# A change to a kernel

A Trainium2 kernel in raw Bass. Each change is traced through the code before it is run; then its result is given, and at the end why.

## The inputs

The reference program's inputs, by name, type and shape:

~~~text
L0_attn_x: float32 [8, 512, 128]
L0_attn_gamma: float32 [128]
L0_attn_beta: float32 [128]
L0_attn_w_ih: float32 [768, 128]
L0_attn_w_hh: float32 [768, 256]
L0_attn_b_ih: float32 [768]
L0_attn_b_hh: float32 [768]
L0_attn_w_out: float32 [128, 256]
L0_attn_b_out: float32 [128]
L0_ffn_gate_W: float32 [8, 128]
L0_ffn_gate_b: float32 [8]
L0_ffn_wi_W: float32 [512, 128]
L0_ffn_wi_b: float32 [512]
L0_ffn_wo_W: float32 [128, 512]
L0_ffn_wo_b: float32 [128]
L0_ffn_lora_A: float32 [8, 4, 128]
L0_ffn_lora_B: float32 [8, 512, 4]
L1_attn_W_in: float32 [1040, 128]
L1_attn_b_in: float32 [1040]
L1_attn_in_ln_w: float32 [128]
L1_attn_in_ln_b: float32 [128]
L1_attn_W_out: float32 [128, 256]
L1_attn_out_ln_w: float32 [128]
L1_attn_out_ln_b: float32 [128]
L1_attn_smear_factor: float32 [16]
L1_attn_log_scale: float32 [16]
L1_ffn_w_gate: int32 [384, 128]
L1_ffn_w_up: int32 [384, 128]
L1_ffn_w_down: int32 [128, 384]
~~~

## The kernel

This version passes the check below. Parts that the changes do not touch are left out, as marked.

~~~python
from contextlib import ExitStack
import concourse.bass as bass
from concourse import mybir
F32 = mybir.dt.float32
BF16 = mybir.dt.bfloat16
FP16 = mybir.dt.float16
I32 = mybir.dt.int32
U32 = mybir.dt.uint32
ALU = mybir.AluOpType
ACT = mybir.ActivationFunctionType
AX = mybir.AxisListType
P = 128
B, S, D = 8, 512, 128
NT = S // P
H = 256
HC = H // P
F, E, R = 512, 8, 4
# ... lines 18 to 24 left out
U = 4
NSTEP = HC * B
GS = P // B
NG = S // GS
class Signal:
    def __init__(self, sem, per=1, credit=0):
        self.sem, self.per, self.credit = sem, per, credit
    def value(self, eng, b, k=None):
        v = b * self.per + (self.credit + (self.per if k is None else k))
        return v if isinstance(v, int) else eng.snap(v)
    def before(self, eng, b):
        return self.value(eng, b, 0)
def build(nc, x_d, gamma_d, beta_d, w_ih_d, w_hh_d, b_ih_d, b_hh_d, w_out_d, b_out_d,
# ... lines 38 to 41 left out
    with top:
        def sb(ctx, name, shape, dt=F32):
            return ctx.enter_context(nc.sbuf_tensor(name, shape, dt))
# ... lines 45 to 76 left out
        kscale = sb(top, "kscale", [P, 4])
        S_gru = kscale[:, 2:3]
        PS = top.enter_context(nc.psum_tensor("PS", [P, 8, 512], F32))
# ... lines 80 to 84 left out
        def signal(name, per=1, credit=0):
            return Signal(top.enter_context(nc.semaphore(name)), per, credit)
# ... lines 87 to 89 left out
        def hold(eng, sem, value):
            eng.wait_ge(sem, value)
            eng.sem_inc(passed, 1)
        def x_moments(dve, s_t, m, st, mv, kept):
            with dve.Fori(0, NT) as k:
                for b in range(B):
                    dve.bn_stats(s_t[:, b, :], X[:, bass.ds(dve.snap(k * B + b), 1), :].rearrange("p o d -> p (o d)")).then_inc(st.sem, 1)
# ... lines 97 to 100 left out
                dve.tensor_scalar(MV[:, bass.ds(dve.snap(k * B), B), :], m[:, :, :], 1.0, None, ALU.mult).then_inc(kept.sem, 1)
# ... lines 102 to 117 left out
        W1 = sb(gru_scope, "W1", [P, HC, 3 * H], FP16)
        W2 = sb(gru_scope, "W2", [P, HC, 3 * H], FP16)
# ... lines 120 to 153 left out
        def load_x(eng, t, first, last, done):
            eng.dma_start(XM[t * B:(t + 1) * B, first:last, :], x_by_step[t][:, first:last, :]).then_inc(done.sem, 16)
        ctx = ExitStack()
        with ctx:
# ... lines 158 to 181 left out
            kept_n = Signal(reduced.sem, 1, 3)
            sc_v = signal("scale_step_v")
# ... lines 184 to 257 left out
            def _(pe):
# ... lines 259 to 274 left out
                pe.wait_ge(sc_v.sem, 5)
# ... lines 276 to 285 left out
            def _(act):
# ... lines 287 to 295 left out
                act.wait_ge(consts.sem, 2)
                act.activation(warm[:, :], half[:, 0:1], ACT.Tanh).then_inc(warmed.sem, 1)
                for i in range(2):
                    act.wait_ge(turned.sem, i + 1)
                    act.activation(whhT[:, i, 0:2 * H], PS[:, i, :], ACT.Copy, scale=0.5).then_inc(kept.sem, 1)
                act.wait_ge(loads_gb.sem, 64)
                for i, (first, last) in enumerate(((0, 4), (4, 6))):
# ... lines 303 to 309 stand in the diff
                act.activation(flat(W1), flat(whhT), ACT.Copy, scale=S_gru).then_inc(high_w.sem, 1)
                act.wait_ge(kept_a.sem, 2)
                act.activation(V1[:, :], wihT[:, :], ACT.Copy, scale=S_gru).then_inc(high_w.sem, 1)
                act.wait_ge(yT_ps.sem, 1)
                act.activation(Y1[:, 0:P], PS[:, 0, 0:P], ACT.Copy).then_inc(y_high.sem, 1)
                act.wait_ge(bias_ps.sem, 1)
                act.wait_ge(consts.sem, 13)
                act.activation(brow[0:3, :], PS[0:3, 7, :].bitcast(BF16), ACT.Copy).then_inc(bias_in.sem, 1)
            @block.vector
            def _(dve):
# ... lines 320 to 327 left out
                dve.tensor_scalar(whhT[:, :, 2 * H:], PS[:, 2, :].rearrange("p (k n) -> p k n", k=HC), 0.25, None,
# ... lines 329 to 336 left out
                dve.tensor_reduce(mrow[:, :], PS[0:1, 5, 0:3 * P].rearrange("p (k n) -> p k n", k=3), AX.X, ALU.max).then_inc(sc_v.sem, 1)
                dve.wait_ge(sc_v.sem, 1)
                dve.tensor_tensor(mrow[:, 1:2], mrow[:, 1:2], mrow[:, 2:3], ALU.mult).then_inc(sc_v.sem, 1)
                dve.wait_ge(sc_v.sem, 2)
                dve.scalar_tensor_tensor(mrow[:, 0:1], mrow[:, 0:1], 0.5, mrow[:, 1:2], ALU.mult, ALU.max).then_inc(sc_v.sem, 1)
                dve.wait_ge(sc_v.sem, 3)
                dve.tensor_scalar(mrow[:, 0:1], mrow[:, 0:1], 2.0 ** -60, None, ALU.max).then_inc(sc_v.sem, 1)
                dve.wait_ge(sc_v.sem, 4)
                dve.tensor_scalar(mrow[:, 0:1].bitcast(I32), mrow[:, 0:1].bitcast(I32), 0x7f800000, None,
                                  ALU.bitwise_and).then_inc(sc_v.sem, 1)
                dve.tensor_tensor(wb[:, :, :], s_ih[:, :, :], bet[:, :].unsqueeze(1).to_broadcast([P, 6, D]), ALU.mult).then_inc(bias_v.sem, 1)
# ... lines 348 to 354 stand in the diff
                    dve.tensor_scalar(dst[:, :], XM[:, j, :], MG[:, j, 0:1], MG[:, j, 3:4],
                                      ALU.subtract, ALU.mult).then_inc(y_ready.sem, 1)
                dve.wait_ge(bias_v.sem, 1)
                dve.tensor_reduce(wbs[:, :], wb[:, :, :], AX.X, ALU.add).then_inc(bias_v.sem, 1)
                dve.wait_ge(bias_v.sem, 2)
                dve.tensor_tensor(bih[:, :], bih[:, :], wbs[:, :], ALU.add).then_inc(bias_v.sem, 1)
# ... lines 361 to 369 left out
                dve.tensor_tensor(BR[:, :], BC[:, :], BP[:, :, 0], ALU.subtract).then_inc(bias_v.sem, 1)
# ... lines 371 to 373 left out
                dve.tensor_tensor(BP[:, :, 2], BR[:, :], BP[:, :, 1], ALU.subtract).then_inc(bias_v.sem, 1)
                dve.wait_ge(high_w.sem, 1)
                dve.scalar_tensor_tensor(flat(W2), flat(whhT), S_gru, flat(W1), ALU.mult, ALU.subtract).then_inc(low_w.sem, 1)
                dve.wait_ge(high_w.sem, 2)
                dve.scalar_tensor_tensor(V2[:, :], wihT[:, :], S_gru, V1[:, :], ALU.mult, ALU.subtract).then_inc(low_w.sem, 1)
                dve.wait_ge(y_high.sem, 1)
                dve.tensor_tensor(Y2[:, 0:P], PS[:, 0, 0:P], Y1[:, 0:P], ALU.subtract).then_inc(y_low.sem, 1)
        SLOTS = GS
        RG = 3
        LAG = 2
        ctx = ExitStack()
        with ctx:
            STx = sb(ctx, "STx", [P, 6])
            rtx = sb(ctx, "rtx", [P, 1, 2])
# ... lines 388 to 407 stand in the diff
            x_back = Signal(loads_x.sem, 16, 32 * GS)
            x_rstd = Signal(rstd.sem, 3, 3)
            yn = Signal(y_ready.sem, 1, 2)
            y_ps = Signal(yT_ps.sem, 1, 1)
            y_hi = Signal(y_high.sem, 1, 1)
            y_lo = Signal(y_low.sem, 1, 1)
            x_kept = signal("x_moments_kept")
            x_done = signal("x_rows_ready")
            batch_ps = Signal(turned.sem, 1, 5)
            batch_in = Signal(kept.sem, 1, 2)
            casts = Signal(bias_v.sem, 1, 11)
# ... lines 419 to 425 stand in the diff
            hn_tr = signal("hn_ps_and_tr")
# ... lines 427 to 433 stand in the diff
            g_ready = signal("g_ready")
            g2_ready = signal("g2_ready")
            X0 = sb(ctx, "X0", [P, D])
            X0b = sb(ctx, "X0b", [P, D])
            T = sb(ctx, "T", [P, D])
            N1 = sb(ctx, "N1", [P, D])
            XF = sb(ctx, "XF", [P, D])
            XH = sb(ctx, "XH", [P, P], FP16)
            XL = sb(ctx, "XL", [P, P], FP16)
# ... lines 443 to 446 left out
            LA = sb(ctx, "LA", [P, 3, E * R], FP16)
            ML = sb(ctx, "ML", [P, 3, E * R], FP16)
            LAT = sb(ctx, "LAT", [P, P], FP16)
            IH = sb(ctx, "IH", [P, FC, P], FP16)
            IL = sb(ctx, "IL", [P, FC, P], FP16)
            OU = [sb(ctx, f"OU{i}", [P, HC, D], FP16) for i in range(2)]
            GA = [sb(ctx, f"GA{i}", [P, E + E * R], FP16) for i in range(2)]
            WI = [sb(ctx, f"WI{i}", [P, F], FP16) for i in range(2)]
            DN = [sb(ctx, f"DN{i}", [P, FC, D], FP16) for i in range(2)]
            LB = sb(ctx, "LB", [P, F], FP16)
            wibs = sb(ctx, "wibs", [P, FC])
            wibq = sb(ctx, "wibq", [P, FC])
            wibp = sb(ctx, "wibp", [P, FC, 3], FP16)
# ... lines 460 to 496 left out
            rows96 = Signal(loads_x0.sem, 1, 16 * GS)
# ... lines 498 to 500 left out
            ilow = Signal(loads_gb.sem, 3, 64)
            xl = Signal(loads_ih.sem, 1, 16)
            fsc = Signal(consts.sem, 1, 14)
            fps = Signal(bias_ps.sem, 1, 1)
            fhi = Signal(bias_in.sem, 1, 1)
            flo = Signal(loads_hh.sem, 1, 16)
            dn = signal("ffn_out_ps")
            t2 = signal("ffn_sum_ready")
            n2 = signal("n2_ready")
            def schedule(eng, steps, inputs, early, late, prepare):
                def value(v):
                    return v if isinstance(v, int) else eng.snap(v)
                def group(j, ring):
                    first = value(j * GS)
# ... lines 515 to 559 left out
            def _(sp):
# ... lines 561 to 588 left out
                for u in range(NG):
                    sp.wait_ge(x_done.sem, u + 1)
                    k, first = u // (NG // NT), (u % (NG // NT)) * GS
# ... lines 592 to 595 left out
            def _(pool):
                def scale(u, i):
# ... lines 598 to 615 left out
                def late(u, s):
                    if s == 13:
                        scale(u, 2)
                    if s == 14:
                        hold(pool, rs[2].sem, rs[2].value(pool, u))
                        pool.tensor_scalar(N2[:, :], T2[:, :], sets[2][1][:, 0:1], sets[2][3][:, 0:1],
                                           ALU.subtract, ALU.mult).then_inc(n2.sem, 1)
                        hold(pool, n2.sem, n2.value(pool, u))
# ... lines 624 to 631 left out
            def _(pe):
                gates = {"r": (pR, 0), "z": (pZ, 1), "n": (pN, 2)}
                by_g1 = [(mc, kc, W) for mc in range(HC) for kc in range(HC) for W in (W1, W2)]
                tiles = [(mc, kc) for mc in range(HC) for kc in range(HC)]
                def product(gate, p, k, state, mc, kc, W, part):
                    bank, g = gates[gate]
                    w = (HC * g + mc) * P
                    at = (mc * U + k) * B
                    return pe.matmul(bank[:, p, at:at + B], W[:, kc, w:w + P], state[:, kc, :, part],
                                     start=False, stop=True, skip_group_check=True)
                def candidate_w2(p, k, state, mc, kc):
                    w = (HC * 2 + mc) * P
                    return pe.matmul(candidate(p)[:, k, mc, :, 1:4:2], W2[:, kc, w:w + P],
                                     state[:, kc, :, HIGH].unsqueeze(2).to_broadcast([P, B, 2]),
                                     start=False, stop=True, skip_group_check=True)
                def candidate_w1(p, k, state, mc, kc):
                    w = (HC * 2 + mc) * P
                    return pe.matmul(candidate(p)[:, k, mc, :, :].rearrange("p b (o i) -> p b o i", o=2), W1[:, kc, w:w + P],
                                     state[:, kc, :, LOW:HIGH + 1].unsqueeze(2).to_broadcast([P, B, 2, 2]),
                                     start=False, stop=True, skip_group_check=True)
                def inject(gates_at, p, rows, start):
                    for bank, which, bias, chunk in gates_at:
                        for mc in range(HC):
                            if which is None:
                                o = bank[:, p, mc * U * B:(mc + 1) * U * B]
                            else:
                                o = candidate(p)[:, :, mc, :, which].rearrange("p u b i -> p u (b i)")
                            if bias is not None:
                                n = 2 * U * B if which == HIGHS else U * B
                                pe.matmul(o, brow[:, (bias + mc) * P:(bias + mc + 1) * P],
                                          ones3[:, 0:n] if which is None else ones3[:, 0:n].rearrange("p (u n) -> p u n", u=U),
                                          start=start and mc == 0, stop=False, skip_group_check=True)
                            if chunk is not None:
                                w = slice((chunk + mc) * P, (chunk + mc + 1) * P)
                                for V, Y in ((V1, Y1), (V2, Y1), (V1, Y2)):
                                    y = Y[:, rows]
                                    pe.matmul(o, V[:, w], y if which is None else y.rearrange("p (u b) -> p u b", u=U),
                                              start=False, stop=False, skip_group_check=True)
                        start = False
                HIGHS, THIRD = slice(1, 4, 2), slice(2, 3)
                r_in = [(pR, None, 0, 0)]
                z_in = [(pZ, None, 2, 2)]
                n_in = [(pN, HIGHS, 4, None), (pN, THIRD, 6, None)]
                xn_in = [(pN, THIRD, None, 4)]
                for at, start in ((r_in, True), (z_in, True), (n_in, True), (xn_in, False)):
                    inject(at, 0, slice(0, U * B), start)
# ... lines 678 to 689 stand in the diff
                    last.then_inc(r_ps.sem, 1)
# ... lines 691 to 700 stand in the diff
                def inputs(j, s):
                    if s == 0:
                        pe.wait_ge(yn.sem, yn.value(pe, j, 0))
                        if not isinstance(j, int) or j > LAG:
                            pe.wait_ge(lg.sem, lg.value(pe, j - 1 - LAG))
                        pe.transpose(p_yT, YNp[:, :], ident[:, :]).then_inc(y_ps.sem, 1)
                    if s == 2:
                        pe.wait_ge(y_lo.sem, y_lo.value(pe, j))
                TERMS = ((0, 0), (0, 1), (1, 0))
                def early(u, s, ring):
                    first = isinstance(u, int) and u == 0
                    if s in (2, 3):
                        c = s - 2
                        if c == 0:
                            pe.wait_ge(states_kept.sem, GS * (u + 1) if isinstance(u, int) else pe.snap(u * GS + GS))
                            if not first:
                                pe.wait_ge(lg.sem, lg.before(pe, u))
                        for h, w in TERMS:
                            last = pe.matmul(p_gy, GB[:, ring, 1 - h, c, :, :].rearrange("p t b -> p (t b)"), OU[w][:, c, :],
# ... lines 720 to 724 left out
                    if s == 10:
                        if not first:
# ... lines 727 to 729 left out
                    if s == 12:
                        pe.wait_ge(xl.sem, xl.value(pe, u))
                        if not first:
# ... lines 733 to 772 left out
                def prepare(a):
# ... lines 774 to 802 left out
                    if a == 30:
                        pe.wait_ge(batch_in.sem, batch_in.value(pe, 0, 7))
                        pe.wait_ge(fsc.sem, fsc.value(pe, 0, 23))
                        rows = PS[0:3, 7, 2 * P:].bitcast(FP16)
# ... lines 807 to 814 left out
                    if a == 4 * GS + 13:
                        pe.wait_ge(wsc.sem, wsc.value(pe, 0, 1))
                        pe.transpose(PS[0:1, 7, 0:P], wmax[:, :], ident[:, :]).then_inc(wsc_ps.sem, 1)
                    if a == 4 * GS + 15:
                        pe.wait_ge(wsc.sem, wsc.value(pe, 0, 2))
                    if a == 5 * GS + 13:
                        pe.wait_ge(wsc.sem, wsc.value(pe, 0, 4))
                        pe.matmul(PS[:, 7, P:P + 1], onesr[:, :], wrow[:, :], start=True, stop=True).then_inc(wsc_ps.sem, 1)
                    if a == 5 * GS + 15:
                        pe.wait_ge(wsc.sem, wsc.value(pe, 0, 6))
                    if a == 6 * GS + 13:
                        pe.wait_ge(hv.sem, hv.value(pe, 0, 3))
                        pe.matmul(PS[:, 7, 0:6], sel8[:, :], hs8[:, :], start=True, stop=True).then_inc(hv_ps.sem, 1)
                    if a == 6 * GS + 15:
                        pe.wait_ge(hv.sem, hv.value(pe, 0, 4))
                schedule(pe, steps, inputs, early, late, prepare)
            @block.scalar
            def _(act):
# ... lines 833 to 859 stand in the diff
                    if s == 0:
                        act.wait_ge(y_ps.sem, y_ps.value(act, j))
                        act.activation(Y1[:, columns(act, j * P + P, P)], p_yT, ACT.Copy).then_inc(y_hi.sem, 1)
                def early(u, s, ring):
                    if s == 10:
                        if not (isinstance(u, int) and u == 0):
# ... lines 866 to 877 left out
                def prepare(a):
                    turned_now = turn_at(a)
                    if turned_now and turned_now[2]:
# ... lines 881 to 887 left out
                        act.activation(dst, src, ACT.Copy, scale=f).then_inc(batch_in.sem, 1)
                    flat3 = lambda w: w[:, :, :].rearrange("p c n -> p (c n)")
                    part = lambda dst, src, f=1.0: act.activation(dst, src, ACT.Copy, scale=f).then_inc(fhi.sem, 1)
                    if a == 22:
                        act.wait_ge(fsc.sem, fsc.value(act, 0, 17))
                        part(flat3(OU[0]), flat3(woutT), fS[:, 0:1])
                        part(GA[0][:, :], gaT[:, :], fS[:, 1:2])
                    if a == 23:
                        part(WI[0][:, :], wiT[:, :], fS[:, 3:4])
                    if a == 25:
                        part(flat3(DN[0]), flat3(woT), fS[:, 2:3])
                    if a == 26:
                        act.wait_ge(fsc.sem, fsc.value(act, 0, 18))
                        part(LB[0:E * R, :], lbT[:, :], fS[0:E * R, 4:5])
                    if a == 27:
                        part(LB[2 * E * R:3 * E * R, :], lbT[:, :], fS[0:E * R, 4:5])
                    if a == 30:
                        act.wait_ge(fps.sem, fps.value(act, 0, 4))
                        act.wait_ge(rows96.sem, rows96.value(act, 0, 2))
                        part(LB[3 * E * R:3 * E * R + 3, :], PS[0:3, 7, 2 * P:].bitcast(FP16))
                    if a == 6 * GS + 1:
                        act.wait_ge(loads_late.sem, 16 * N_LATE)
                        act.activation(hs8[:, 4:6], hs8[:, 2:4], ACT.Exp, scale=-2.0).then_inc(hexp.sem, 1)
                    if a == 6 * GS + 2:
                        act.wait_ge(hexp.sem, hexp.value(act, 0, 1))
                        act.activation(hs8[:, 2:4], hs8[:, 0:2], ACT.Exp, scale=-1.0).then_inc(hexp.sem, 1)
                    if a == 6 * GS + 3:
                        act.wait_ge(hexp.sem, hexp.value(act, 0, 2))
                        act.activation(hs8[:, 0:2], hs8[:, 0:2], ACT.Exp).then_inc(hexp.sem, 1)
                    if a == 7 * GS + 3:
                        act.wait_ge(wsc.sem, wsc.value(act, 0, 8))
                        act.activation(WH[:, :], wguT[:, :], ACT.Copy, scale=W_UP).then_inc(wsplit.sem, 1)
                schedule(act, steps, inputs, early, late, prepare)
# ... lines 921 to 938 stand in the diff
                    n2 = (first + (s + 1)) * 2 if isinstance(first, int) else dve.snap(first * 2 + 2 * (s + 1))
# ... lines 940 to 959 stand in the diff
                    s_t, m, _, _ = sets[i]
                    hold(dve, st[i].sem, st[i].value(dve, u))
                    dve.bn_aggr(m[:, :], s_t[:, :]).then_inc(mv[i].sem, 1)
                def normal(u, i, dst, src, done):
                    _, m, _, r_s = sets[i]
                    dve.wait_ge(rs[i].sem, rs[i].value(dve, u))
                    dve.tensor_scalar(dst[:, :], src, m[:, 0:1], r_s[:, 0:1], ALU.subtract, ALU.mult).then_inc(done.sem, 1)
                def inputs(j, s):
                    if s == 0:
                        dve.wait_ge(y_hi.sem, y_hi.value(dve, j))
                        at = columns(dve, j * P + P, P)
                        dve.tensor_tensor(Y2[:, at], p_yT, Y1[:, at], ALU.subtract).then_inc(y_lo.sem, 1)
                    if s == 1:
                        if j + 2 in (X_FIRST, X_NEXT):
                            dve.wait_ge(loads_x.sem, loads_x.before(dve, GS if j + 2 == X_FIRST else 2 * GS))
                        dve.bn_stats(STx[:, :], rows_of(j + 2 if isinstance(j, int) else dve.snap(j + 2))).then_inc(x_stats.sem, 1)
# ... lines 976 to 978 left out
                    if s == 5:
                        dve.wait_ge(x_rstd.sem, x_rstd.value(dve, j))
                        at = columns(dve, j + 2, 1)
                        dve.tensor_scalar(YNp[:, :], XM[:, at, :].rearrange("p o d -> p (o d)"),
                                          mx4[:, 0, 0:1], mx4[:, 0, 3:4], ALU.subtract, ALU.mult).then_inc(yn.sem, 1)
                        dve.tensor_scalar(MG[:, at, :].rearrange("p o k -> p (o k)"), mx4[:, 0, :], 1.0, None,
                                          ALU.mult).then_inc(x_kept.sem, 1)
                def early(u, s, ring):
                    if s == 2:
                        dve.tensor_scalar(X0[:, :], rows_of(u), MG[:, group_at(u), 0:1].rearrange("p o k -> p (o k)"),
                                          MG[:, group_at(u), 2:3].rearrange("p o k -> p (o k)"),
                                          ALU.subtract, ALU.mult).then_inc(x0.sem, 1)
# ... lines 991 to 1009 left out
                    if s == 11:
                        dve.wait_ge(xfT.sem, xfT.value(dve, u))
                        dve.tensor_tensor(XL[:, :], p_xfT, XH[:, :], ALU.subtract).then_inc(xl.sem, 1)
# ... lines 1013 to 1020 left out
                    if s == 14:
# ... lines 1022 to 1026 left out
                        dve.scalar_tensor_tensor(LA[:, 2, :], p_ga[:, E:], LORA_IN, LA[:, 0, :], ALU.mult, ALU.subtract).then_inc(lg.sem, 1)
# ... lines 1028 to 1034 left out
                def late(u, s):
                    if 7 <= s <= 9:
                        c = (slice(0, 1), slice(1, 3), slice(3, 4))[s - 7]
                        dve.wait_ge(inter.sem, inter.value(dve, u))
                        dve.scalar_tensor_tensor(IL[:, c, :], p_base.rearrange("p (c n) -> p c n", c=FC)[:, c, :], 0.0, IH[:, c, :],
                                                 ALU.max, ALU.subtract).then_inc(ilow.sem, 1)
                    if s == 11:
                        if not (isinstance(u, int) and u == 0):
                            dve.wait_ge(n2.sem, n2.before(dve, u))
# ... lines 1044 to 1050 left out
                def prepare(a):
# ... lines 1052 to 1054 left out
                    low = lambda dst, src, f, high: dve.scalar_tensor_tensor(dst, src, f, high, ALU.mult, ALU.subtract).then_inc(flo.sem, 1)
# ... lines 1056 to 1111 left out
                    if a == 25:
# ... lines 1113 to 1115 left out
                        dve.tensor_tensor(wibq[:, :], wibs[:, :], wibp[:, :, 0], ALU.subtract).then_inc(fsc.sem, 1)
# ... lines 1117 to 1122 left out
                    if a == 28:
# ... lines 1124 to 1126 left out
                        dve.tensor_tensor(wibp[:, :, 2], wibq[:, :], wibp[:, :, 1], ALU.subtract).then_inc(fsc.sem, 1)
                    if a == 3 * GS + 10:
                        dve.wait_ge(batch_in.sem, batch_in.value(dve, 0, 11))
                        dve.tensor_reduce(wmax[:, :], wguT[:, :], AX.X, ALU.max, apply_absolute_value=True).then_inc(wsc.sem, 1)
                    if a == 4 * GS + 14:
                        dve.wait_ge(wsc_ps.sem, wsc_ps.value(dve, 0, 1))
                        dve.tensor_reduce(wrow[:, :], PS[0:1, 7, 0:P], AX.X, ALU.max).then_inc(wsc.sem, 1)
                    if a == 5 * GS + 5:
                        dve.wait_ge(wsc.sem, wsc.value(dve, 0, 2))
                        dve.tensor_scalar(wrow[:, :], wrow[:, :], 1.0, None, ALU.max).then_inc(wsc.sem, 1)
                    if a == 5 * GS + 10:
                        dve.wait_ge(wsc.sem, wsc.value(dve, 0, 3))
                        dve.tensor_scalar(wrow[:, :].bitcast(I32), wrow[:, :].bitcast(I32), 0x7f800000, None,
                                          ALU.bitwise_and).then_inc(wsc.sem, 1)
                    if a == 5 * GS + 14:
                        dve.wait_ge(wsc_ps.sem, wsc_ps.value(dve, 0, 2))
                        dve.tensor_scalar(wk[:, 0:1], PS[:, 7, P:P + 1], 2.0 ** -14, None, ALU.mult).then_inc(wsc.sem, 1)
                        dve.tensor_scalar(TANH_K, PS[:, 7, P:P + 1], 0.5 * 2.0 ** -14 / (127.0 * XSCALE), None, ALU.mult).then_inc(wsc.sem, 1)
                    if a == 6 * GS + 5:
                        dve.wait_ge(wsc.sem, wsc.value(dve, 0, 6))
                        dve.reciprocal(W_UP, wk[:, 0:1]).then_inc(wsc.sem, 1)
                        dve.scalar_tensor_tensor(DOWN_K, TANH_K, 4.0, TANH_K, ALU.mult, ALU.mult).then_inc(wsc.sem, 1)
# ... lines 1149 to 1157 left out
                    if a in (7 * GS + 5, 7 * GS + 10):
                        half_w = slice(0, HID) if a == 7 * GS + 5 else slice(HID, 2 * HID)
                        dve.wait_ge(wsplit.sem, wsplit.value(dve, 0, 1))
                        dve.wait_ge(wsc.sem, wsc.value(dve, 0, 8))
                        dve.scalar_tensor_tensor(WL[:, half_w], wguT[:, half_w], W_UP, WH[:, half_w], ALU.mult, ALU.subtract).then_inc(wsplit.sem, 1)
# ... lines 1163 to 1176 left out
        ctx = ExitStack()
        with ctx:
# ... lines 1179 to 1205 left out
            QA = sb(ctx, "QA", [P, NT, 4, 32], BF16)
# ... lines 1207 to 1249 left out
            first_in = [signal("first_stacks_in", 16 * 14), Signal(x_done.sem, 16 * 12, NG)]
# ... lines 1251 to 1285 left out
            n2 = signal("a_n2_ready", NT)
# ... lines 1287 to 1374 left out
            def _(sp):
                def project(b, p):
# ... lines 1377 to 1393 left out
                    if not (isinstance(b, int) and b < 2):
                        sp.wait_ge(e_ps.sem, sp.snap(b * (NI * NG4) - NI * NG4))
                    sp.dma_start(KS[96:KF, p, :, :], one(ad[at]).rearrange("(h r) n -> r h n", r=6)).then_inc(stack_in[p].sem, 16)
                    for heads, done in ((slice(0, 8), stack_in[p]), (slice(8, HEADS), late_in[p])):
                        for r, part in enumerate((0, 0, 0, 1, 1, 2)):
                            sp.dma_start(QS[r * DH:(r + 1) * DH, p, heads, :], head_rows(qd, part)[:, heads, :]).then_inc(done.sem, 16)
                        for r, part in enumerate((0, 1, 2, 0, 1, 0)):
                            sp.dma_start(KS[r * DH:(r + 1) * DH, p, heads, :], head_rows(kd, part)[:, heads, :]).then_inc(done.sem, 16)
                def project_first():
# ... lines 1403 to 1405 left out
                    def back(dst, dram, order, heads, done):
                        for r, part in enumerate(order):
                            sp.dma_start(dst[r * DH:(r + 1) * DH, 0, heads, :],
                                         dram[0][part].rearrange("(h d) n -> d h n", d=DH)[:, heads, :]).then_inc(done.sem, 16)
# ... lines 1410 to 1430 left out
                for p, done in ((0, first_in[0]), (1, stack_in[1])):
                    sp.dma_start(QS[96:KM, p, :, :], onesb[:, :].unsqueeze(1).to_broadcast([KM - 96, HEADS, S])).then_inc(done.sem, 16)
# ... lines 1433 to 1442 left out
            def _(pool):
# ... lines 1444 to 1448 left out
                def split(b, i):
# ... lines 1450 to 1462 left out
                    pool.tensor_tensor(RES[:, :], src[:, c, :], dst[:, c, 0, :], ALU.subtract).then_inc(parts.sem, 1)
# ... lines 1464 to 1466 left out
                    pool.tensor_tensor(dst[:, c, 2, :], RES[:, :], dst[:, c, 1, :], ALU.subtract).then_inc(parts.sem, 1)
# ... lines 1468 to 1489 left out
                def scale(b, i):
# ... lines 1491 to 1493 left out
                def output(b, p, i):
# ... lines 1495 to 1500 left out
                    if i == 36:
                        pool.wait_ge(n1.sem, n1.value(pool, b))
                        pool.tensor_tensor(N1[:, :, :], N1[:, :, :], olw[:, :].unsqueeze(1).to_broadcast([P, NT, D]), ALU.mult).then_inc(n1w.sem, 1)
                        pool.wait_ge(n1w.sem, n1w.value(pool, b, 1))
                        pool.tensor_tensor(N1[:, :, :], N1[:, :, :], olb[:, :].unsqueeze(1).to_broadcast([P, NT, D]), ALU.add).then_inc(n1w.sem, 1)
                    if i == 40:
                        scale(b, 1)
                    if i == 43:
                        hold(pool, n2.sem, n2.value(pool, b))
# ... lines 1510 to 1532 left out
                def max_parts(b, p, g, k):
                    part = lambda r: QA[:, :, :, r].rearrange("p t i -> p i t")
                    mx = MX[:, g % 2, :, :]
                    if k == 1:
# ... lines 1537 to 1539 left out
                        pool.tensor_copy(part(3), mx).then_inc(qa.sem, 1)
                        pool.wait_ge(qa.sem, qa.value(pool, b, 5 * g + 1))
                        pool.tensor_tensor(MR[:, :, :], mx, part(3), ALU.subtract).then_inc(qa.sem, 1)
                        pool.wait_ge(qa.sem, qa.value(pool, b, 5 * g + 2))
                        pool.tensor_copy(part(4), MR[:, :, :]).then_inc(qa.sem, 1)
                        pool.wait_ge(qa.sem, qa.value(pool, b, 5 * g + 3))
                        pool.tensor_tensor(part(5), MR[:, :, :], part(4), ALU.subtract).then_inc(qa.sem, 2)
# ... lines 1547 to 1566 left out
            def _(pe):
                def project_qk(b, p, i):
                    first = isinstance(b, int) and b == 0
# ... lines 1570 to 1613 left out
                def product(b, c, bank):
                    pe.matmul(PS[:, bank, :], winT[:, c * P:(c + 1) * P], XT[:, b, :], start=True, stop=True).then_inc(qk_ps.sem, 1)
# ... lines 1616 to 1852 left out
            def _(act):
                act.activation(warm[:, :], half[:, 0:1], ACT.Tanh).then_inc(warmed.sem, 1)
                act.wait_ge(acon2.sem, 2)
                def project_qk(b, p, i):
                    first = isinstance(b, int) and b == 0
                    if i == 4:
                        act.wait_ge(xnT_ps.sem, xnT_ps.value(act, b))
                        act.activation(XT[:, p, :], p_b, ACT.Identity, scale=ilw[:, 0:1], bias=ilb[:, 0:1]).then_inc(xnT.sem, 1)
# ... lines 1861 to 1872 left out
                    if i == 8:
                        act.wait_ge(yb.sem, yb.value(act, b))
                        act.activation(SG[:, :, :], YB[:, :, :], ACT.Tanh, scale=0.5).then_inc(th.sem, 1)
# ... lines 1876 to 1880 left out
                def turned(b, bank):
                    act.wait_ge(xnT_ps.sem, xnT_ps.value(act, b))
                    act.activation(XT[:, b, :], PS[:, bank, :], ACT.Identity, scale=ilw[:, 0:1], bias=ilb[:, 0:1]).then_inc(xnT.sem, 1)
                def queries(b, c, bank):
# ... lines 1885 to 1887 left out
                    act.activation(QF[:, c, :], PS[:, bank, :], ACT.Identity, scale=qsc[:, 4 + c:5 + c], bias=bqs[:, c:c + 1]).then_inc(qk.sem, 1)
                def keys(b, c, bank):
# ... lines 1890 to 1892 left out
                    act.activation(KK[:, c, :], PS[:, bank, :], ACT.Identity, scale=qsc[:, c:c + 1], bias=bks[:, c:c + 1]).then_inc(kk1.sem, 1)
                    act.activation(KF_[:, c, :], PS[:, bank, :], ACT.Identity, bias=bqk[:, 2 + c:3 + c]).then_inc(qk.sem, 1)
                def smear_gate(b):
                    act.wait_ge(yb.sem, yb.value(act, b))
                    act.activation(SG[:, :, :], YB[:, :, :], ACT.Tanh, scale=0.5).then_inc(th.sem, 1)
# ... lines 1898 to 1918 left out
                def project_v(b, p, i, before):
                    for t in {30: (0,), 32: (1,), 34: (2,), 36: (3,)}.get(i, ()):
                        act.wait_ge(vp_ps.sem, vp_ps.value(act, b, t + 1))
                        act.activation(VV[:, p, t, :, 0:DH], PS[:, 7 - t % 2, 0:DE].rearrange("p (h d) -> p h d", d=DH), ACT.Copy).then_inc(vv.sem, 1)
                        act.activation(TH[:, t % 2, :], PS[:, 7 - t % 2, DE:], ACT.Tanh, scale=0.5).then_inc(pth.sem, 1)
# ... lines 1924 to 1966 left out
                def gate(b, c):
# ... lines 1968 to 1971 left out
                    act.activation(TG[:, k % 2, :], p_gu[:, k % 2, 0, :], ACT.Tanh, scale=TANH_K).then_inc(tg.sem, 1)
                def keep_down(b):
# ... lines 1974 to 1976 left out
                    act.activation(DT, p_dn, ACT.Identity, scale=DOWN_K).then_inc(dt.sem, 1)
# ... lines 1978 to 2012 left out
            def _(dve):
# ... lines 2014 to 2021 left out
                def value_bias(steps):
                    for n in steps:
# ... lines 2024 to 2027 left out
                        if n == 1:
                            dve.tensor_tensor(bvr[:, 0, :], bvpy[:, 0:2 * DE], bvp[:, 0, :], ALU.subtract).then_inc(bv.sem, 1)
# ... lines 2030 to 2310 left out
~~~

## The check

Each version is built for the chip and then run in the instruction-level simulator with its race detector on. The run must end, and the outputs must be finite and agree with the reference within bounds. A version can fail by a data race, a semaphore race, a deadlock, NaN or inf, wrong values, a read of memory that it has not written, or a refusal by the build. The simulator fills memory that was never written with NaN and refuses most reads of bytes that still belong to an earlier tile. The race detector takes semaphore waits and drains, with what follows from them, as order. Queue order serves between TensorE's matmuls and transposes, except in the row-tile case below; on another engine it does not order a compute instruction's write after an earlier compute instruction's read, whatever the distance. It also counts as data races, when nothing orders them, two engines on one PSUM bank and 32-partition quadrant, reads included; two matmuls from different row tiles of one tiling mode into one bank and quadrant; and two Pool instructions in which different Q7 cores both read or both write the same 16 partitions, the cores being counted from each operand's start partition. A wait on an engine's compute instruction covers its earlier compute instructions. Most reads of SBUF or PSUM bytes last written under another tensor's name are refused, padding included.

## Change 1, to the kernel above

~~~diff
--- before.py
+++ after.py
@@ -303,7 +303,7 @@
                     act.wait_ge(turned.sem, 4 + i)
                     act.activation(wihT[:, first * P:last * P], PS[:, 3 + i, 0:(last - first) * P], ACT.Copy,
                                    scale=gam[:, 0:1]).then_inc(kept_a.sem, 1)
-                act.wait_ge(sc_v.sem, 8)
+                act.wait_ge(sc_v.sem, 9)
                 act.wait_ge(kept_n.sem, 4)
                 act.wait_ge(kept.sem, 2)
                 flat = lambda w: w[:, :, :].rearrange("p a b -> p (a b)")
@@ -348,7 +348,8 @@
                 dve.wait_ge(sc_p.sem, 2)
                 dve.tensor_scalar(kscale[:, 0:1], PS[:, 6, 0:1], 2.0 ** -15, None, ALU.mult).then_inc(sc_v.sem, 1)
                 dve.tensor_scalar(kscale[:, 1:2], PS[:, 6, 0:1], 2.0 ** -14, None, ALU.mult).then_inc(sc_v.sem, 1)
-                dve.wait_ge(sc_v.sem, 7)
+                dve.tensor_scalar(kscale[:, 3:4], PS[:, 6, 0:1], -2.0 ** -15, None, ALU.mult).then_inc(sc_v.sem, 1)
+                dve.wait_ge(sc_v.sem, 8)
                 dve.reciprocal(kscale[:, 2:3], kscale[:, 1:2]).then_inc(sc_v.sem, 1)
                 dve.wait_ge(rstd.sem, 3)
                 for j, dst in enumerate((YN, YNp)):
@@ -388,20 +389,23 @@
             mx4 = sb(ctx, "mx4", [P, 1, 4])
             wmax = sb(ctx, "wmax", [P, 1])
             wrow = sb(ctx, "wrow", [1, 1])
-            HR = sb(ctx, "HR", [P, NSTEP, 4])
-            GQ = sb(ctx, "GQ", [P, HC, B, 4], FP16)
+            HR = sb(ctx, "HR", [P, NSTEP, 3])
+            GQ = sb(ctx, "GQ", [P, 2, HC, B, 3], FP16)
             GB = sb(ctx, "GB", [P, RG, 2, HC, GS, B], FP16)
             RQ = sb(ctx, "RQ", [P, NSTEP, 4])
-            ZQ = sb(ctx, "ZQ", [P, NSTEP, 4])
-            NQ = sb(ctx, "NQ", [P, NSTEP, 4])
-            v_ = sb(ctx, "v_", [P, NSTEP, 4])
-            LOW, HIGH = 2, 3
+            ZT = sb(ctx, "ZT", [P, NSTEP, 3])
+            HG = sb(ctx, "HG", [P, NSTEP])
+            LOW, HIGH = 1, 2
             warm = sb(ctx, "warm2", [P, 1])
             pR = PS[:, 0:2, :]
             pZ = PS[:, 2:4, :]
             pN = PS[:, 4:6, :]
             def candidate(p):
                 return pN[:, p, 0:4 * U * NSTEP].rearrange("p (u c b i) -> p u c b i", u=U, c=HC, i=4)
+            def v_of(p):
+                return pN[:, p, 4 * U * NSTEP:4 * U * NSTEP + 4 * NSTEP]
+            def n_of(p):
+                return pN[:, p, 4 * U * NSTEP + 4 * NSTEP:4 * U * NSTEP + 7 * NSTEP]
             hr_start = signal("hr_start")
             x_stats = Signal(stats.sem, 1, 2)
             x_aggr = Signal(aggr.sem, 1, 2)
@@ -419,7 +423,7 @@
             hexp = Signal(kept_a.sem, 1, 2)
             hv = Signal(reduced.sem, 1, 4)
             hv_ps = Signal(high_w.sem, 1, 2)
-            wsc = Signal(sc_v.sem, 1, 8)
+            wsc = Signal(sc_v.sem, 1, 9)
             wsc_ps = Signal(sc_p.sem, 1, 2)
             wsplit = Signal(low_w.sem, 1, 2)
             r_ps = signal("r_ps")
@@ -427,7 +431,7 @@
             z_ps = signal("z_ps")
             tz_ready = signal("tz_ready")
             v_ready = signal("v_ready")
-            n_ready = signal("n_ready")
+            n_and_old = signal("candidate_and_old_part_ready")
             half_ready = signal("half_state_ready")
             states_kept = signal("states_kept")
             g1_ready = signal("g1_ready")
@@ -678,12 +682,14 @@
                 def steps(first, s, ring):
                     p, k = s // U % 2, s % U
                     n = first + (s + 1) if isinstance(first, int) else pe.snap(first + (s + 1))
-                    state = GQ
+                    state = GQ[:, 1 - s % 2, :, :, :]
                     pe.wait_ge(g1_ready.sem, n)
                     for w in by_g1:
                         product("r", p, k, state, *w, HIGH)
                     for w in tiles:
                         candidate_w2(p, k, state, *w)
+                    for w in tiles[:2]:
+                        product("z", p, k, state, *w, W2, HIGH)
                     pe.wait_ge(g2_ready.sem, n)
                     for w in tiles:
                         last = product("r", p, k, state, *w, W1, LOW)
@@ -691,10 +697,11 @@
                     for w in tiles:
                         last = candidate_w1(p, k, state, *w)
                     last.then_inc(hn_tr.sem, 1)
-                    for w in by_g1:
-                        product("z", p, k, state, *w, HIGH)
-                    for w in tiles:
-                        last = product("z", p, k, state, *w, W1, LOW)
+                    for w in tiles[2:]:
+                        product("z", p, k, state, *w, W2, HIGH)
+                    for part in (HIGH, LOW):
+                        for w in tiles:
+                            last = product("z", p, k, state, *w, W1, part)
                     last.then_inc(z_ps.sem, 1)
                     rows = columns(pe, first * B + (s // U + 1) * (U * B), U * B)
                     inject((r_in, z_in, n_in, xn_in)[k], 1 - p, rows, k < 3)
@@ -833,27 +840,31 @@
                 act.activation(warm[:, :], half[:, 0:1], ACT.Tanh).then_inc(warmed.sem, 1)
                 gate_scale = act.alloc_register("gate_scale")
                 n_scale = act.alloc_register("n_scale")
+                minus_scale = act.alloc_register("minus_scale")
                 act.load(gate_scale, kscale[0:1, 0:1].bitcast(I32))
                 act.load(n_scale, kscale[0:1, 1:2].bitcast(I32))
+                act.load(minus_scale, kscale[0:1, 3:4].bitcast(I32))
                 def keep(n, ring, s):
                     act.wait_ge(g2_ready.sem, n + 1)
-                    act.activation(GB[:, ring, :, :, s, :].rearrange("p i c b -> p c b i"), GQ[:, :, :, LOW:HIGH + 1],
+                    act.activation(GB[:, ring, :, :, s, :].rearrange("p i c b -> p c b i"), GQ[:, s % 2, :, :, LOW:HIGH + 1],
                                    ACT.Copy).then_inc(states_kept.sem, 1)
                 def steps(first, s, ring):
                     p, k = s // U % 2, s % U
                     n = first + (s + 1) if isinstance(first, int) else act.snap(first + (s + 1))
                     now = lambda bank: bank[:, p, 0:U * NSTEP].rearrange("p (c u b) -> p c u b", c=HC, u=U)[:, :, k, :]
-                    third = lambda x: x[:, :, 2].rearrange("p (c b) -> p c b", c=HC)
+                    member = lambda x, i: x[:, :, i].rearrange("p (c b) -> p c b", c=HC)
                     if isinstance(first, int) and first == 0 and s == 0:
-                        act.wait_ge(hr_start.sem, 6)
+                        act.wait_ge(hr_start.sem, 5)
                     act.wait_ge(r_ps.sem, n)
-                    act.activation(third(RQ), now(pR), ACT.Tanh, scale=gate_scale).then_inc(hn_tr.sem, 1)
+                    act.activation(member(RQ, 2), now(pR), ACT.Tanh, scale=gate_scale).then_inc(hn_tr.sem, 1)
+                    act.wait_ge(z_ps.sem, n)
+                    act.activation(member(ZT, 1), now(pZ), ACT.Tanh, scale=minus_scale).then_inc(tz_ready.sem, 1)
+                    act.wait_ge(v_ready.sem, n)
+                    act.activation(n_of(p).rearrange("p (n i) -> p n i", i=3)[:, :, 0:2],
+                                   v_of(p).rearrange("p (n i) -> p n i", i=4)[:, :, 3:4].to_broadcast([P, NSTEP, 2]),
+                                   ACT.Tanh, scale=n_scale).then_inc(n_and_old.sem, 1)
                     if not (isinstance(first, int) and first + s == 0):
                         keep(first + s, *((ring, s - 1) if s else ((ring - 1) % RG, GS - 1)))
-                    act.wait_ge(z_ps.sem, n)
-                    act.activation(third(ZQ), now(pZ), ACT.Tanh, scale=gate_scale).then_inc(tz_ready.sem, 1)
-                    act.wait_ge(v_ready.sem, n)
-                    act.activation(NQ[:, :, 1:4:2], v_[:, :, 3:4].to_broadcast([P, NSTEP, 2]), ACT.Tanh, scale=n_scale).then_inc(n_ready.sem, 1)
                     if isinstance(first, int) and first + s == S - 1:
                         keep(S, ring, s)
                 def inputs(j, s):
@@ -921,18 +932,18 @@
             @block.vector
             def _(dve):
                 dve.memset(RQ[:, :, :], 1.0).then_inc(hr_start.sem, 1)
-                dve.memset(ZQ[:, :, :], 1.0).then_inc(hr_start.sem, 1)
-                dve.memset(NQ[:, :, :], 0.0).then_inc(hr_start.sem, 1)
-                dve.memset(GQ[:, :, :, HIGH], 0.0).then_inc(g1_ready.sem, 1)
-                dve.memset(GQ[:, :, :, LOW], 0.0).then_inc(g2_ready.sem, 1)
+                dve.memset(ZT[:, :, :], 1.0).then_inc(hr_start.sem, 1)
+                dve.memset(HG[:, :], 0.0).then_inc(half_ready.sem, 1)
+                dve.memset(GQ[:, 1, :, :, :], 0.0).then_inc(hr_start.sem, 1)
                 dve.wait_ge(hr_start.sem, 3)
+                dve.sem_inc(g1_ready.sem, 1)
+                dve.sem_inc(g2_ready.sem, 1)
                 dve.memset(RQ[:, :, 0], 0.0).then_inc(hr_start.sem, 1)
-                dve.memset(ZQ[:, :, 0], 0.0).then_inc(hr_start.sem, 1)
-                dve.memset(ZQ[:, :, 3], -1.0).then_inc(hr_start.sem, 1)
+                dve.memset(ZT[:, :, 0], 0.0).then_inc(hr_start.sem, 1)
                 dve.memset(fmx[:, :], 0.0).then_inc(fsc.sem, 1)
                 dve.memset(LAT[3 * E * R:, :], 1.0).then_inc(rows96.sem, 1)
                 dve.memset(LB[3 * E * R:, :], 0.0).then_inc(rows96.sem, 1)
-                dve.wait_ge(hr_start.sem, 6)
+                dve.wait_ge(hr_start.sem, 5)
                 def steps(first, s, ring):
                     p, k = s // U % 2, s % U
                     n = first + (s + 1) if isinstance(first, int) else dve.snap(first + (s + 1))
@@ -940,20 +951,22 @@
                     by_chunk = lambda x: x.rearrange("p (c b) -> p c b", c=HC)
                     one_row = lambda x: x.rearrange("p n i -> p (n i)")
                     hn_and_xn = candidate(p)[:, k, :, :, :].rearrange("p c b i -> p (c b i)")
+                    states = GQ[:, s % 2, :, :, :]
                     dve.wait_ge(hn_tr.sem, n2)
-                    dve.tensor_tensor_scan(one_row(v_[:, :, :]), one_row(RQ[:, :, :]), hn_and_xn, 0.0,
+                    dve.tensor_tensor_scan(v_of(p), one_row(RQ[:, :, :]), hn_and_xn, 0.0,
                                            ALU.mult, ALU.add).then_inc(v_ready.sem, 1)
-                    if not (isinstance(first, int) and first == 0 and s == 0):
-                        dve.wait_ge(half_ready.sem, n - 1 if isinstance(first, int) else dve.snap(first + s))
                     dve.wait_ge(tz_ready.sem, n)
-                    dve.wait_ge(n_ready.sem, n)
-                    dve.tensor_tensor_scan(GQ[:, :, :, :].rearrange("p c b i -> p (c b i)"), one_row(ZQ[:, :, :]), one_row(NQ[:, :, :]), 0.0,
+                    dve.wait_ge(half_ready.sem, n)
+                    dve.scalar_tensor_tensor(n_of(p).rearrange("p (n i) -> p n i", i=3)[:, :, 2], ZT[:, :, 1], 1.0, HG[:, :],
+                                             ALU.subtract, ALU.mult).then_inc(n_and_old.sem, 1)
+                    dve.wait_ge(n_and_old.sem, n2)
+                    dve.tensor_tensor_scan(states.rearrange("p c b i -> p (c b i)"), one_row(ZT[:, :, :]), n_of(p), 0.0,
                                            ALU.mult, ALU.add).then_inc(g1_ready.sem, 1)
-                    dve.tensor_tensor_scan(one_row(HR[:, :, :]), one_row(ZQ[:, :, :]), one_row(NQ[:, :, :]), 0.0,
+                    dve.tensor_tensor_scan(one_row(HR[:, :, :]), one_row(ZT[:, :, :]), n_of(p), 0.0,
                                            ALU.mult, ALU.add).then_inc(g_ready.sem, 1)
                     dve.wait_ge(g_ready.sem, n)
-                    dve.tensor_tensor(GQ[:, :, :, LOW], by_chunk(HR[:, :, 3]), GQ[:, :, :, HIGH], ALU.subtract).then_inc(g2_ready.sem, 1)
-                    dve.tensor_scalar(NQ[:, :, 0:3:2], HR[:, :, 3:4].to_broadcast([P, NSTEP, 2]), -0.5, None, ALU.mult).then_inc(half_ready.sem, 1)
+                    dve.tensor_tensor(states[:, :, :, LOW], by_chunk(HR[:, :, 2]), states[:, :, :, HIGH], ALU.subtract).then_inc(g2_ready.sem, 1)
+                    dve.tensor_scalar(HG[:, :], HR[:, :, 2], -0.5, None, ALU.mult).then_inc(half_ready.sem, 1)
                 def stats(u, i, src):
                     dve.bn_stats(sets[i][0][:, :], src).then_inc(st[i].sem, 1)
                 def aggregate(u, i):
~~~

### Trace

1. Hunks in order.
   - ACT's wait on `sc_v` goes from 8 to 9.
   - DVE gains a write of `kscale[:, 3:4]`, and its wait before the reciprocal goes from 7 to 8.
   - `HR` shrinks to 3 members. `GQ` gains a two-slot dimension and drops to 3 members. `ZQ`, `NQ` and `v_` go; `ZT` and `HG` arrive. LOW and HIGH become 1 and 2. `v_of(p)` and `n_of(p)` are placed in `pN`.
   - The credit of `wsc` goes to 9. `n_ready` becomes `n_and_old`.
   - PE `steps` reads `GQ[:, 1 - s % 2]` and reorders the z products.
   - ACT gets a third scale register, a new order in `steps`, a tanh into `n_of(p)` and a later `keep`.
   - DVE gets new start-up memsets and increments, a scan into `v_of(p)`, the old part into `n_of(p)`, and two scans that read `n_of(p)`.

2. Counts on `sc_v`. Increments 1 to 5 come from the `mrow` chain. The three `kscale` writes make 6, 7 and 8, and the reciprocal makes 9. DVE's wait for 8 covers `kscale[:, 1:2]`. ACT's wait for 9 covers columns 0 to 3 before the weight scaling, and the register loads come later on ACT. `wsc` bases its counts on 9, so its later values move along. `kscale` is `[P, 4]`, so column 3 exists.

3. Space inside the bank. NSTEP is 2 * 8 = 16. The candidate area is 4 * 4 * 16 = 256 fp32. `v_of` takes 256 to 319 and `n_of` takes 320 to 367, below 512. Both lie in bank 4 + p, in the same bank as the candidate products. All of these accesses cover 128 partitions, hence all four quadrants. The outputs are fp32 and each DVE instruction has at most one PSUM input: `hn_and_xn` for the first scan, `n_of(p)` for the two later ones. These operands are legal.

4. Start-up. `hr_start` gets 3 from `RQ`, `ZT` and `GQ[:, 1]`, then 2 from the zeroed columns, which makes 5, matching both waits for 5. `g1_ready` and `g2_ready` are raised after the wait for 3, so PE at s = 0 reads a cleared `GQ[:, 1]`. `HG` raises `half_ready` to 1, and step 0 waits for n = 1. At s = 1 the wait is 2, met by the end of step 0. At s = 15 with first = 0 it is 16, again the previous step's increment.

5. Arithmetic. With t = tanh of the negated gate, member 0 gives 0 + n, member 1 gives t * n + n, and member 2 adds (t - 1) * HG, with HG = -HR/2. That is the weighted candidate plus z times the old state, on one consistent doubled scale. LOW is overwritten by HR minus HIGH. `ZT` member 2 stays 1.0 and member 0 is 0, so the recurrence restarts for each element. No fault shows here.

6. Reuse of a `GQ` slot. Does DVE at step s overwrite the slot that `keep` still copies for step s - 2? ACT performs that keep in step s - 1, ahead of step s's z tanh. DVE waits for `tz_ready` n, an increment of a later ACT instruction, and a wait covers earlier ones. The slot is free. PE's reads of that slot at step s - 1 precede its `z_ps` increment for step s, which leads to the same `tz_ready`.

7. Does anything keep ACT and DVE apart in bank 4 + p? Step 0, p = 0, n = 1:
   - ACT: `act.wait_ge(v_ready.sem, n)`, then the tanh reads `v_of(0)` and writes `n_of(0)` members 0 and 1, bank 4, incrementing `n_and_old`.
   - DVE: after the scan that raises `v_ready`, it waits for `tz_ready` 1 and `half_ready` 1, then `scalar_tensor_tensor` writes member 2 of `n_of(0)`, bank 4.

   `tz_ready` is raised by the ACT instruction before the candidate tanh, so it does not cover that tanh. `half_ready` is DVE's own. In the other direction ACT's `v_ready` comes from the DVE instruction before the old part. Only `dve.wait_ge(n_and_old.sem, n2)` joins the two, and it stands after both. Nothing orders the pair. The addresses are disjoint, yet the Trainium skill's PSUM page says that a collision is decided by bank and 32-partition quadrant, disjoint columns included. This is an unordered conflict in every step.

8. PE against the second scan. At step 1 PE waits for `g1_ready` 2: one from start-up and one from step 0's scan into `states`. It then issues the r products and `candidate_w2`, which writes bank 4 for p = 0. Meanwhile DVE's second scan, into `HR`, still reads `n_of(0)` in bank 4. That scan raises `g_ready`, and PE learns of it only through `g2_ready` 2, waited for after `candidate_w2`. So TensorE writes and VectorE reads one bank with no order. In the replaced code this scan read `ZQ` and `NQ` in SBUF. Step 2 repeats it; a change of p, as from s = 3 to s = 4, moves PE to bank 5 and escapes for that step only.

9. Remaining places. The early z products write bank 2 + p after `g1_ready`, whose scan followed `tz_ready`, so ACT's read is finished. The injection at k = 2 and 3 goes to bank 4 + (1 - p), whose last DVE use ended before an earlier `g2_ready`. `n_and_old` receives one ACT and one DVE increment a step, and both are needed for 2n; neither engine can run a step ahead, since ACT's next tanh needs `v_ready` n + 1. The z tanh ahead of the wait for `v_ready` makes no cycle: PE raises `z_ps` without needing this step's v.

10. Weighing. Shapes, counts, start-up values and the formula hold. Two bank conflicts do not: ACT's candidate tanh against DVE's old part, already in step 0 and on every schedule, and then PE's `candidate_w2` against DVE's `HR` scan at step 1. The first is met first. The forecast is a report from the race detector on PSUM bank 4.

Verdict before the run: it fails with a data race (chance of passing: 4 in 100).

### Result

The version failed with a data race.

~~~text
PsumBankConflict: PSUM bank conflict (core 0): DVE WRITE(PS) and the earlier Activation WRITE(PS) both use PSUM bank 4, partitions 0-31, and nothing orders them: the earlier instruction is Activation instruction #25 and engine DVE is only synchronized with Activation instructions through #24.
Prior Instruction I-23857 : ACT Activation wait:S[v_ready]>=1 out=[dt.float32@PS_set+2368:[[4096, 128], [3, 16], [1, 2]]] in=[dt.float32@PS_set+2307:[[4096, 128], [4, 16], [0, 2]], 0, R[Activation_n_scale], 0] func=ActivationFunctionType.Tanh  update:S[candidate_and_old_part_ready]++1
Current Instruction I-28328 : DVE TensorScalarPtr wait:S[half_state_ready]>=1 out=[dt.float32@PS_set+2370:[[4096, 128], [3, 16]]] in=[dt.float32@ZT_set+1:[[48, 128], [3, 16]], 1, dt.float32@HG_set:[[16, 128], [1, 16]]] op0=AluOpType.subtract reverse0=False op1=AluOpType.mult reverse1=False apply_transpose=False is_tensor_scalar_addr=False is_scalar_tensor_tensor=True is_tensor_tensor_scan=False negate_second_output=False  update:S[candidate_and_old_part_ready]++1
~~~

## Trying a fix

Step 7 found the reported fault: DVE's old part waits for `half_ready` 1, while ACT instruction #25, the candidate tanh, is covered only through #24. A wait for `n_and_old` 2n - 1 supplies the order. Step 8's `candidate_w2` fault is mended too, by issuing those products after `g2_ready`.

~~~diff
--- before.py
+++ after.py
@@ -687,6 +687,4 @@
                     for w in by_g1:
                         product("r", p, k, state, *w, HIGH)
-                    for w in tiles:
-                        candidate_w2(p, k, state, *w)
                     for w in tiles[:2]:
                         product("z", p, k, state, *w, W2, HIGH)
@@ -696,4 +694,5 @@
                     last.then_inc(r_ps.sem, 1)
                     for w in tiles:
+                        candidate_w2(p, k, state, *w)
                         last = candidate_w1(p, k, state, *w)
                     last.then_inc(hn_tr.sem, 1)
@@ -958,4 +957,5 @@
                     dve.wait_ge(tz_ready.sem, n)
                     dve.wait_ge(half_ready.sem, n)
+                    dve.wait_ge(n_and_old.sem, n2 - 1 if isinstance(first, int) else dve.snap(first * 2 + (2 * s + 1)))
                     dve.scalar_tensor_tensor(n_of(p).rearrange("p (n i) -> p n i", i=3)[:, :, 2], ZT[:, :, 1], 1.0, HG[:, :],
                                              ALU.subtract, ALU.mult).then_inc(n_and_old.sem, 1)
~~~

The previous step leaves `n_and_old` at 2n - 2, so 2n - 1 can only be ACT's tanh of this step; DVE's own increment follows the wait, and no cycle arises. `g2_ready` n follows DVE's wait for `g_ready`, so the `HR` scan has left the bank before any candidate product. `hn_tr` still covers both product kinds. The added snapped count takes the place of one the change removed. A left-out use of banks 4 and 5 remains the main risk. Chance of passing: 83 in 100.

The patched version passed the check.

The pass confirms that the two mends together leave no conflict that the check reports; the patched version was not run on a chip. The patch cures both faults. It gives up the overlap of the old part with the candidate tanh, and the early issue of `candidate_w2` before `g2_ready`; the placement in `pN` and the early z products stay. No run tested the `candidate_w2` hunk alone, so its need rests on step 8.

## Why change 1 failed

What decides the case is the rule of the PSUM page quoted in step 7: bank and quadrant count, not bytes. Before the change `NQ` and `ZQ` lay in SBUF. ACT wrote members 1 and 3 of `NQ`, DVE wrote members 0 and 2, and disjoint members there needed no mutual order; the wait for `n_ready` ordered the scans' reads.

The same move brought in step 8's pair. While DVE's second scan read SBUF, the order given by `g1_ready` was enough for `candidate_w2`. Once that scan reads `n_of(p)`, TensorE has to wait for a signal that follows the scan, and `g2_ready` is one.

A chip is exposed too. The PSUM page says the hardware does not arbitrate: overlapping accesses raise `PSUM_COLLISION`, and a colliding ScalarE or VectorE write is mostly dropped. ACT's tanh and DVE's old part become ready close together, so overlap is likely (not run).

The trace in hindsight. The forecast before the first run was right, and steps 7 and 3 decided it: the operands fit and are legal one by one, but share a bank. Recounted: 256 + 64 + 48 = 368 words, below 512; `sc_v` reaches 5 + 3 + 1 = 9; `hr_start` reaches 3 + 2 = 5.

The first run stopped before it could settle step 8, and the patched version mended both places at once, so no run shows the second report. The patched version keeps the `GQ` slots, start-up counts, formula and PSUM placement, so its pass supports steps 2 to 6 in the simulator, and step 9 apart from the order that the patch added.

To carry over. When a change moves a buffer from SBUF into PSUM, check that any two accesses to one bank and quadrant by different engines among ScalarE, VectorE and TensorE are ordered, reads included. Disjoint columns that were safe in SBUF no longer suffice, and a semaphore raised by the instruction before the conflicting one does not cover it.
